# A start lag of eight steps between the two interleaved attention generators

A Trainium2 kernel in Tile, reviewed for correctness before it was run.

## The reference

~~~python
import numpy as np
import jax
import jax.numpy as jnp
def _softmax(x, axis=-1):
    return jax.nn.softmax(x, axis=axis)
def _gelu(x):
    return jax.nn.gelu(x, approximate=True)
def _silu(x):
    return jax.nn.silu(x)
def _sigmoid(x):
    return jax.nn.sigmoid(x)
def _layernorm(x, axis=-1, eps=1e-05):
    m = jnp.mean(x, axis=axis, keepdims=True)
    v = jnp.var(x, axis=axis, keepdims=True)
    return (x - m) / jnp.sqrt(v + eps)
def _scatter_add(tgt, idx, src, axis=0):
    return tgt.at[idx].add(src)
def _segment_sum(src, seg, n):
    return jax.ops.segment_sum(src, seg, n)
kernel_name = 'mk_decoder_preln_d1_seqx_r4_1a9427'
def setup_inputs(seed: int=0):
    np.random.seed(seed)
    _w = jnp.asarray
    def _rec_inputs():
        import jax
        import jax.numpy as jnp
        _rk = jax.random.key(seed)
        x = -0.0002928 + 1 * jax.random.normal(jax.random.fold_in(_rk, 1), (8, 112, 256), jnp.float32)
        _lenS = 112 - jax.random.randint(jax.random.fold_in(_rk, 7), (8,), 0, max(1, 112 // 4) + 1, jnp.int32)
        _lenS2 = 375 - jax.random.randint(jax.random.fold_in(_rk, 8), (8,), 0, max(1, 375 // 4) + 1, jnp.int32)
        _ctx_1024P = jax.random.normal(jax.random.fold_in(_rk, 11), (8, 16, 256), jnp.float32)
        _ctx_1024c = jax.random.dirichlet(jax.random.fold_in(_rk, 511), 0.3 * jnp.ones((16,), jnp.float32), (8, 375))
        _ctx_1024t = jnp.einsum('bsk,bkd->bsd', _ctx_1024c, _ctx_1024P)
        _ctx_1024t = _ctx_1024t * jax.lax.rsqrt(jnp.mean(jnp.square(_ctx_1024t)) + 1e-12) * 0.953939
        ctx_1024 = -1.39393e-06 + 0.999914 * (_ctx_1024t + 0.3 * jax.random.normal(jax.random.fold_in(_rk, 611), (8, 375, 256), jnp.float32))
        _validS = jnp.arange(112)[None, :] < _lenS[:, None]
        _validS2 = jnp.arange(375)[None, :] < _lenS2[:, None]
        _causal = jnp.tril(jnp.ones((112, 112), dtype=bool))
        mask_Bx1xSxS2_ik1 = jnp.where(jnp.broadcast_to(_validS2[:, None, None, :], (8, 1, 112, 375)), 1, 0).astype(jnp.int32)
        return (x, ctx_1024, mask_Bx1xSxS2_ik1)
    x, ctx_1024, mask_Bx1xSxS2_ik1 = _rec_inputs()
    def _L0_attn_setup():
        import jax, jax.numpy as jnp
        import numpy as np
        D_MODEL = 256
        N_HEADS = 16
        D_HEAD = D_MODEL // N_HEADS
        SEQ = 512
        BATCH = 2
        key = jax.random.key(seed)
        ks = jax.random.split(key, 9)
        s = 1.0 / np.sqrt(D_MODEL)
        inp = {'x': jax.random.normal(ks[0], (BATCH, SEQ, D_MODEL), dtype=jnp.float32), 'Wq': jax.random.uniform(ks[1], (D_MODEL, D_MODEL), jnp.float32, -s, s), 'bq': jax.random.uniform(ks[2], (D_MODEL,), jnp.float32, -s, s), 'Wk': jax.random.uniform(ks[3], (D_MODEL, D_MODEL), jnp.float32, -s, s), 'bk': jax.random.uniform(ks[4], (D_MODEL,), jnp.float32, -s, s), 'Wv': jax.random.uniform(ks[5], (D_MODEL, D_MODEL), jnp.float32, -s, s), 'bv': jax.random.uniform(ks[6], (D_MODEL,), jnp.float32, -s, s), 'Wo': jax.random.uniform(ks[7], (D_MODEL, D_MODEL), jnp.float32, -s, s), 'bo': jax.random.uniform(ks[8], (D_MODEL,), jnp.float32, -s, s)}
        return inp
    _L0_attn_all = _L0_attn_setup()
    _L0_attn_in = {k: v for k, v in _L0_attn_all.items() if k in ('Wq', 'bq', 'Wk', 'bk', 'Wv', 'bv', 'Wo', 'bo')}
    del _L0_attn_all
    def _L0_xattn_setup():
        import jax, jax.numpy as jnp
        import numpy as np
        EMBED = 256
        HEADS = 16
        HEAD_DIM = EMBED // HEADS
        key = jax.random.key(seed)
        ks = jax.random.split(key, 10)
        N, S = (2, 512)
        query = jax.random.normal(ks[0], (N, S, EMBED), dtype=jnp.float32)
        key_t = jax.random.normal(ks[1], (N, S, EMBED), dtype=jnp.float32)
        value = jax.random.normal(ks[2], (N, S, EMBED), dtype=jnp.float32)
        mask = jax.random.randint(ks[3], (N, 1, S, S), 0, 2, dtype=jnp.int32)
        s = 1.0 / np.sqrt(HEAD_DIM)
        Wq = jax.random.normal(ks[4], (HEAD_DIM, HEAD_DIM), dtype=jnp.float32) * s
        Wk = jax.random.normal(ks[5], (HEAD_DIM, HEAD_DIM), dtype=jnp.float32) * s
        Wv = jax.random.normal(ks[6], (HEAD_DIM, HEAD_DIM), dtype=jnp.float32) * s
        Wo = jax.random.normal(ks[7], (EMBED, EMBED), dtype=jnp.float32) * (1.0 / np.sqrt(EMBED))
        bo = jnp.zeros((EMBED,), dtype=jnp.float32)
        return {'query': query, 'key': key_t, 'value': value, 'mask': mask, 'Wq': Wq, 'Wk': Wk, 'Wv': Wv, 'Wo': Wo, 'bo': bo}
    _L0_xattn_all = _L0_xattn_setup()
    _L0_xattn_in = {k: v for k, v in _L0_xattn_all.items() if k in ('Wq', 'Wk', 'Wv', 'Wo', 'bo')}
    del _L0_xattn_all
    def _L0_ffn_setup():
        import jax, jax.numpy as jnp
        import numpy as np
        B, S = (2, 256)
        E, TOPK = (8, 2)
        HIDDEN, HEADS, NSLOTS = (256, 4, 64)
        HEAD_K = HIDDEN // HEADS
        HEAD_V = HIDDEN // HEADS
        GATE_NORM = 8.0
        SCALE = 1.0
        EPS = 1e-05
        CHUNK = 64
        CAP = S
        def rms_norm(x, w, eps=EPS):
            y = x * jax.lax.rsqrt(jnp.mean(x * x, axis=-1, keepdims=True) + eps)
            return y * w
        def swish(x):
            return x * jax.nn.sigmoid(x)
        def gsa_chunk(q, k, v, s, g):
            EBH = q.shape[:3]
            T, Dk, Dv, M = (q.shape[3], q.shape[-1], v.shape[-1], s.shape[-1])
            Nc = T // CHUNK
            def to_chunks(x):
                return jnp.moveaxis(x.reshape(EBH + (Nc, CHUNK, x.shape[-1])), 3, 0)
            qc, kc, vc, sc, gc = map(to_chunks, (q, k, v, s, g))
            Gc = jnp.cumsum(gc, axis=-2)
            tril = jnp.tril(jnp.ones((CHUNK, CHUNK), q.dtype))
            hk0 = jnp.zeros(EBH + (Dk, M), q.dtype)
            hv0 = jnp.zeros(EBH + (M, Dv), q.dtype)
            def step(carry, xs):
                hk, hv = carry
                qt, kt, vt, st, Gt = xs
                dec = jnp.exp(Gt)
                s_in = st * jnp.exp(-Gt)
                A = jnp.einsum('ebhik,ebhjk->ebhij', qt, kt) * SCALE * tril
                ok = dec * (jnp.einsum('ebhij,ebhjm->ebhim', A, s_in) + SCALE * jnp.einsum('ebhik,ebhkm->ebhim', qt, hk))
                qv = jax.nn.softmax(ok, axis=-1)
                qvg = qv * dec
                Tm = jnp.einsum('ebhim,ebhjm->ebhij', qvg, s_in) * tril
                ov = jnp.einsum('ebhij,ebhjd->ebhid', Tm, vt) + jnp.einsum('ebhim,ebhmd->ebhid', qvg, hv)
                gl = jnp.exp(Gt[..., -1, :])
                s_rem = st * jnp.exp(Gt[..., -1:, :] - Gt)
                hk = hk * gl[..., None, :] + jnp.einsum('ebhck,ebhcm->ebhkm', kt, s_rem)
                hv = hv * gl[..., :, None] + jnp.einsum('ebhcm,ebhcd->ebhmd', s_rem, vt)
                return ((hk, hv), ov)
            _, ov = jax.lax.scan(step, (hk0, hv0), (qc, kc, vc, sc, Gc))
            return jnp.moveaxis(ov, 0, 3).reshape(EBH + (T, Dv))
        def forward(hidden_states, norm_w, Wg, Wq, Wk, Wv, Wf, gnorm_w, Wo):
            b, s, d = hidden_states.shape
            x = rms_norm(hidden_states, norm_w)
            scores = jax.nn.softmax(jnp.einsum('bsd,ed->bse', x, Wg), axis=-1)
            rw, sel = jax.lax.top_k(scores, TOPK)
            rw = rw / jnp.sum(rw, axis=-1, keepdims=True)
            routing_mask = jax.nn.one_hot(sel, E, dtype=jnp.int32).sum(2)
            s_eff = s * TOPK
            xr = jnp.repeat(x, TOPK, axis=1).reshape(b * s_eff, d)
            batch_idx = jnp.repeat(jnp.arange(b), s_eff)
            combined = batch_idx * E + sel.reshape(-1)
            sorted_indices = jnp.argsort(combined)
            x_sorted = xr[sorted_indices]
            counts = routing_mask.sum(1)
            flat_end = (jnp.cumsum(counts, axis=1) + jnp.arange(b)[:, None] * s_eff).reshape(-1)
            start = jnp.concatenate([jnp.zeros((1,), flat_end.dtype), flat_end[:-1]])
            pos = jnp.arange(CAP)[None, :] + start[:, None]
            trunc = pos + counts.reshape(-1)[:, None] - CAP
            mask = (trunc < flat_end[:, None]) & (trunc >= 0) & (trunc >= start[:, None])
            trunc = jnp.where(mask, trunc, 0)
            xe = x_sorted[trunc.reshape(-1)].reshape(b * E, CAP, d) * mask[..., None]
            xe = xe.reshape(b, E, CAP, d).transpose(1, 0, 2, 3)
            q = jnp.einsum('ebtd,kd->ebtk', xe, Wq).reshape(E, b, CAP, HEADS, HEAD_K)
            k = jnp.einsum('ebtd,ekd->ebtk', xe, Wk).reshape(E, b, CAP, HEADS, HEAD_K)
            v = jnp.einsum('ebtd,ekd->ebtk', xe, Wv).reshape(E, b, CAP, HEADS, HEAD_V)
            f = jnp.einsum('ebtd,ekd->ebtk', xe, Wf).reshape(E, b, CAP, HEADS, NSLOTS)
            g = jax.nn.log_sigmoid(f) / GATE_NORM
            slot = 1.0 - jnp.exp(g)
            q, k = (swish(q), swish(k))
            tr = lambda a: a.transpose(0, 1, 3, 2, 4)
            o = gsa_chunk(tr(q), tr(k), tr(v), tr(slot), tr(g)).transpose(0, 1, 3, 2, 4)
            gathered = o.transpose(1, 0, 2, 3, 4).reshape(b * E * CAP, HEADS, HEAD_V)
            gathered = gathered * mask.reshape(-1)[:, None, None]
            resort = jnp.zeros((b * s_eff, HEADS, HEAD_V), gathered.dtype).at[trunc.reshape(-1)].add(gathered)
            restored = resort[jnp.argsort(sorted_indices)].reshape(b, s, TOPK, HEADS, HEAD_V)
            out = (restored * rw[..., None, None]).sum(2).reshape(b, s, HIDDEN)
            return jnp.einsum('bsd,od->bso', rms_norm(out, gnorm_w), Wo)
        key = jax.random.key(seed)
        ks = jax.random.split(key, 8)
        w = 0.02
        return {'hidden_states': jax.random.normal(ks[0], (B, S, HIDDEN), jnp.float32), 'norm_w': jnp.ones((HIDDEN,), jnp.float32), 'Wg': jax.random.normal(ks[1], (E, HIDDEN), jnp.float32) * w, 'Wq': jax.random.normal(ks[2], (HIDDEN, HIDDEN), jnp.float32) * w, 'Wk': jax.random.normal(ks[3], (E, HIDDEN, HIDDEN), jnp.float32) * w, 'Wv': jax.random.normal(ks[4], (E, HIDDEN, HIDDEN), jnp.float32) * w, 'Wf': jax.random.normal(ks[5], (E, HEADS * NSLOTS, HIDDEN), jnp.float32) * w, 'gnorm_w': jnp.ones((HIDDEN,), jnp.float32), 'Wo': jax.random.normal(ks[6], (HIDDEN, HIDDEN), jnp.float32) * w}
    _L0_ffn_all = _L0_ffn_setup()
    _L0_ffn_in = {k: v for k, v in _L0_ffn_all.items() if k in ('norm_w', 'Wg', 'Wq', 'Wk', 'Wv', 'Wf', 'gnorm_w', 'Wo')}
    del _L0_ffn_all
    return {'x': x, 'ctx_1024': ctx_1024, 'mask_Bx1xSxS2_ik1': mask_Bx1xSxS2_ik1, 'L0_attn_Wq': _L0_attn_in['Wq'], 'L0_attn_bq': _L0_attn_in['bq'], 'L0_attn_Wk': _L0_attn_in['Wk'], 'L0_attn_bk': _L0_attn_in['bk'], 'L0_attn_Wv': _L0_attn_in['Wv'], 'L0_attn_bv': _L0_attn_in['bv'], 'L0_attn_Wo': _L0_attn_in['Wo'], 'L0_attn_bo': _L0_attn_in['bo'], 'L0_xattn_Wq': _L0_xattn_in['Wq'], 'L0_xattn_Wk': _L0_xattn_in['Wk'], 'L0_xattn_Wv': _L0_xattn_in['Wv'], 'L0_xattn_Wo': _L0_xattn_in['Wo'], 'L0_xattn_bo': _L0_xattn_in['bo'], 'L0_ffn_norm_w': _L0_ffn_in['norm_w'], 'L0_ffn_Wg': _L0_ffn_in['Wg'], 'L0_ffn_Wq': _L0_ffn_in['Wq'], 'L0_ffn_Wk': _L0_ffn_in['Wk'], 'L0_ffn_Wv': _L0_ffn_in['Wv'], 'L0_ffn_Wf': _L0_ffn_in['Wf'], 'L0_ffn_gnorm_w': _L0_ffn_in['gnorm_w'], 'L0_ffn_Wo': _L0_ffn_in['Wo']}
def reference(x, ctx_1024, mask_Bx1xSxS2_ik1, L0_attn_Wq, L0_attn_bq, L0_attn_Wk, L0_attn_bk, L0_attn_Wv, L0_attn_bv, L0_attn_Wo, L0_attn_bo, L0_xattn_Wq, L0_xattn_Wk, L0_xattn_Wv, L0_xattn_Wo, L0_xattn_bo, L0_ffn_norm_w, L0_ffn_Wg, L0_ffn_Wq, L0_ffn_Wk, L0_ffn_Wv, L0_ffn_Wf, L0_ffn_gnorm_w, L0_ffn_Wo):
    import jax
    import jax.numpy as jnp
    def _L0_attn_ref(x, Wq, bq, Wk, bk, Wv, bv, Wo, bo):
        import jax, jax.numpy as jnp
        import numpy as np
        D_MODEL = 256
        N_HEADS = 16
        D_HEAD = D_MODEL // N_HEADS
        SEQ = 512
        BATCH = 2
        B, S, D = x.shape
        H, Dh = (N_HEADS, D_HEAD)
        q = (x @ Wq + bq).reshape(B, S, H, Dh).transpose(0, 2, 1, 3)
        k = (x @ Wk + bk).reshape(B, S, H, Dh).transpose(0, 2, 1, 3)
        v = (x @ Wv + bv).reshape(B, S, H, Dh).transpose(0, 2, 1, 3)
        scores = jnp.einsum('bhqd,bhkd->bhqk', q, k) / jnp.sqrt(jnp.float32(Dh))
        causal = jnp.tril(jnp.ones((S, S), dtype=bool))
        scores = jnp.where(causal[None, None], scores, jnp.float32(-jnp.inf))
        attn = jax.nn.softmax(scores, axis=-1)
        h = jnp.einsum('bhqk,bhkd->bhqd', attn, v)
        h = h.transpose(0, 2, 1, 3).reshape(B, S, D)
        return h @ Wo + bo
    def _L0_xattn_ref(query, key, value, mask, Wq, Wk, Wv, Wo, bo):
        import jax, jax.numpy as jnp
        import numpy as np
        EMBED = 256
        HEADS = 16
        HEAD_DIM = EMBED // HEADS
        N, Q, _ = query.shape
        K = key.shape[1]
        q = query.reshape(N, Q, HEADS, HEAD_DIM)
        k = key.reshape(N, K, HEADS, HEAD_DIM)
        v = value.reshape(N, K, HEADS, HEAD_DIM)
        q = jnp.einsum('nqhd,ed->nqhe', q, Wq)
        k = jnp.einsum('nkhd,ed->nkhe', k, Wk)
        v = jnp.einsum('nkhd,ed->nkhe', v, Wv)
        energy = jnp.einsum('nqhd,nkhd->nhqk', q, k)
        energy = jnp.where(mask == 0, jnp.float32(-1e+20), energy)
        attn = jax.nn.softmax(energy / jnp.sqrt(jnp.float32(EMBED)), axis=3)
        out = jnp.einsum('nhqk,nkhd->nqhd', attn, v).reshape(N, Q, EMBED)
        return out @ Wo.T + bo
    def _L0_ffn_ref(hidden_states, norm_w, Wg, Wq, Wk, Wv, Wf, gnorm_w, Wo):
        import jax, jax.numpy as jnp
        import numpy as np
        B, S = (2, 256)
        E, TOPK = (8, 2)
        HIDDEN, HEADS, NSLOTS = (256, 4, 64)
        HEAD_K = HIDDEN // HEADS
        HEAD_V = HIDDEN // HEADS
        GATE_NORM = 8.0
        SCALE = 1.0
        EPS = 1e-05
        CHUNK = 64
        CAP = S
        def rms_norm(x, w, eps=EPS):
            y = x * jax.lax.rsqrt(jnp.mean(x * x, axis=-1, keepdims=True) + eps)
            return y * w
        def swish(x):
            return x * jax.nn.sigmoid(x)
        def gsa_chunk(q, k, v, s, g):
            EBH = q.shape[:3]
            T, Dk, Dv, M = (q.shape[3], q.shape[-1], v.shape[-1], s.shape[-1])
            Nc = T // CHUNK
            def to_chunks(x):
                return jnp.moveaxis(x.reshape(EBH + (Nc, CHUNK, x.shape[-1])), 3, 0)
            qc, kc, vc, sc, gc = map(to_chunks, (q, k, v, s, g))
            Gc = jnp.cumsum(gc, axis=-2)
            tril = jnp.tril(jnp.ones((CHUNK, CHUNK), q.dtype))
            hk0 = jnp.zeros(EBH + (Dk, M), q.dtype)
            hv0 = jnp.zeros(EBH + (M, Dv), q.dtype)
            def step(carry, xs):
                hk, hv = carry
                qt, kt, vt, st, Gt = xs
                dec = jnp.exp(Gt)
                s_in = st * jnp.exp(-Gt)
                A = jnp.einsum('ebhik,ebhjk->ebhij', qt, kt) * SCALE * tril
                ok = dec * (jnp.einsum('ebhij,ebhjm->ebhim', A, s_in) + SCALE * jnp.einsum('ebhik,ebhkm->ebhim', qt, hk))
                qv = jax.nn.softmax(ok, axis=-1)
                qvg = qv * dec
                Tm = jnp.einsum('ebhim,ebhjm->ebhij', qvg, s_in) * tril
                ov = jnp.einsum('ebhij,ebhjd->ebhid', Tm, vt) + jnp.einsum('ebhim,ebhmd->ebhid', qvg, hv)
                gl = jnp.exp(Gt[..., -1, :])
                s_rem = st * jnp.exp(Gt[..., -1:, :] - Gt)
                hk = hk * gl[..., None, :] + jnp.einsum('ebhck,ebhcm->ebhkm', kt, s_rem)
                hv = hv * gl[..., :, None] + jnp.einsum('ebhcm,ebhcd->ebhmd', s_rem, vt)
                return ((hk, hv), ov)
            _, ov = jax.lax.scan(step, (hk0, hv0), (qc, kc, vc, sc, Gc))
            return jnp.moveaxis(ov, 0, 3).reshape(EBH + (T, Dv))
        def forward(hidden_states, norm_w, Wg, Wq, Wk, Wv, Wf, gnorm_w, Wo):
            b, s, d = hidden_states.shape
            x = rms_norm(hidden_states, norm_w)
            scores = jax.nn.softmax(jnp.einsum('bsd,ed->bse', x, Wg), axis=-1)
            rw, sel = jax.lax.top_k(scores, TOPK)
            rw = rw / jnp.sum(rw, axis=-1, keepdims=True)
            routing_mask = jax.nn.one_hot(sel, E, dtype=jnp.int32).sum(2)
            s_eff = s * TOPK
            xr = jnp.repeat(x, TOPK, axis=1).reshape(b * s_eff, d)
            batch_idx = jnp.repeat(jnp.arange(b), s_eff)
            combined = batch_idx * E + sel.reshape(-1)
            sorted_indices = jnp.argsort(combined)
            x_sorted = xr[sorted_indices]
            counts = routing_mask.sum(1)
            flat_end = (jnp.cumsum(counts, axis=1) + jnp.arange(b)[:, None] * s_eff).reshape(-1)
            start = jnp.concatenate([jnp.zeros((1,), flat_end.dtype), flat_end[:-1]])
            pos = jnp.arange(CAP)[None, :] + start[:, None]
            trunc = pos + counts.reshape(-1)[:, None] - CAP
            mask = (trunc < flat_end[:, None]) & (trunc >= 0) & (trunc >= start[:, None])
            trunc = jnp.where(mask, trunc, 0)
            xe = x_sorted[trunc.reshape(-1)].reshape(b * E, CAP, d) * mask[..., None]
            xe = xe.reshape(b, E, CAP, d).transpose(1, 0, 2, 3)
            q = jnp.einsum('ebtd,kd->ebtk', xe, Wq).reshape(E, b, CAP, HEADS, HEAD_K)
            k = jnp.einsum('ebtd,ekd->ebtk', xe, Wk).reshape(E, b, CAP, HEADS, HEAD_K)
            v = jnp.einsum('ebtd,ekd->ebtk', xe, Wv).reshape(E, b, CAP, HEADS, HEAD_V)
            f = jnp.einsum('ebtd,ekd->ebtk', xe, Wf).reshape(E, b, CAP, HEADS, NSLOTS)
            g = jax.nn.log_sigmoid(f) / GATE_NORM
            slot = 1.0 - jnp.exp(g)
            q, k = (swish(q), swish(k))
            tr = lambda a: a.transpose(0, 1, 3, 2, 4)
            o = gsa_chunk(tr(q), tr(k), tr(v), tr(slot), tr(g)).transpose(0, 1, 3, 2, 4)
            gathered = o.transpose(1, 0, 2, 3, 4).reshape(b * E * CAP, HEADS, HEAD_V)
            gathered = gathered * mask.reshape(-1)[:, None, None]
            resort = jnp.zeros((b * s_eff, HEADS, HEAD_V), gathered.dtype).at[trunc.reshape(-1)].add(gathered)
            restored = resort[jnp.argsort(sorted_indices)].reshape(b, s, TOPK, HEADS, HEAD_V)
            out = (restored * rw[..., None, None]).sum(2).reshape(b, s, HIDDEN)
            return jnp.einsum('bsd,od->bso', rms_norm(out, gnorm_w), Wo)
        return forward(hidden_states, norm_w, Wg, Wq, Wk, Wv, Wf, gnorm_w, Wo)
    x = x + _L0_attn_ref(_layernorm(x, axis=-1), L0_attn_Wq, L0_attn_bq, L0_attn_Wk, L0_attn_bk, L0_attn_Wv, L0_attn_bv, L0_attn_Wo, L0_attn_bo)
    x = x + _L0_xattn_ref(_layernorm(x, axis=-1), ctx_1024, ctx_1024, mask_Bx1xSxS2_ik1, L0_xattn_Wq, L0_xattn_Wk, L0_xattn_Wv, L0_xattn_Wo, L0_xattn_bo)
    x = x + _L0_ffn_ref(_layernorm(x, axis=-1), L0_ffn_norm_w, L0_ffn_Wg, L0_ffn_Wq, L0_ffn_Wk, L0_ffn_Wv, L0_ffn_Wf, L0_ffn_gnorm_w, L0_ffn_Wo)
    return x
_drawn_inputs = setup_inputs
def setup_inputs(seed=0):
    import zlib
    import numpy as np
    out = dict(_drawn_inputs(seed))
    spreads = {'L0_xattn_bo': (0.0, 0.1), 'L0_ffn_norm_w': (1.0, 0.2), 'L0_ffn_gnorm_w': (1.0, 0.2)}
    factors = {'L0_attn_bq': 8.0, 'L0_attn_bk': 8.0, 'L0_ffn_Wq': 8.0, 'L0_ffn_Wk': 8.0, 'L0_ffn_Wf': 8.0}
    for name, (base, spread) in spreads.items():
        noise = np.random.default_rng([zlib.crc32(name.encode()), seed]).standard_normal(out[name].shape)
        drawn = base * np.exp(spread * noise) if base else spread * noise
        out[name] = jnp.asarray(drawn.astype(out[name].dtype))
    for name, factor in factors.items():
        out[name] = (out[name] * factor).astype(out[name].dtype)
    return out
~~~

## The kernel before

This version deadlocked:

~~~text
DeadlockException: Deadlock detected!
Tile cx_4380 (needed by I-4381, InstDMACopy from kernel.py::290) is waiting for a slot of tag 'cx' (without tag= or offset=, a tile's tag is its name) of pool 'at' (bufs=1); all of that tag's slots are held by cx_4321.
Tile xb_4377 (needed by I-4378, InstTensorTensor from kernel.py::200) is waiting for a slot of tag 'xb' (without tag= or offset=, a tile's tag is its name) of pool 'at' (bufs=1); all of that tag's slots are held by xb_4318.
Tile cm_4215 (needed by I-4216, InstTensorScalarPtr from kernel.py::467) is waiting for a slot of tag 'cm' (without tag= or offset=, a tile's tag is its name) of pool 'ff' (bufs=2); all of that tag's slots are held by cm_3949, cm_4073.
Tile saz_4067 (needed by I-4068, InstTensorTensor from kernel.py::257) is waiting for a slot of tag 'saz' (without tag= or offset=, a tile's tag is its name) of pool 'at' (bufs=3); all of that tag's slots are held by saz_3930, saz_3943, saz_3989.
Tile pfv_3898 (needed by I-3899, InstMatmult from kernel.py::189) is waiting for a slot of tag 'psc' of pool 'ps' (bufs=4); all of that tag's slots are held by psc2_3820, psc2_3873, psc3_3821, psc3_3874.
If the tiles on a line above must be live at the same time, raise bufs= for their tag or give some of them another tag.
  line 606, in kernel: with tile.TileContext(nc) as tc:
~~~

~~~python
from contextlib import ExitStack
import concourse.bass as bass
import concourse.tile as tile
from concourse import mybir
from concourse.masks import make_identity
from concourse._compat import with_exitstack
F32 = mybir.dt.float32
I32 = mybir.dt.int32
U32 = mybir.dt.uint32
AF = mybir.ActivationFunctionType
ALU = mybir.AluOpType
AX = mybir.AxisListType
B, S, D = 8, 112, 256
S2, T2, NT2 = 375, 125, 3
H, DH = 16, 16
E = 8
FH, FD = 4, 64
P = 128
EPS = 1e-5
HALF = B // 2
DEPTH, EVERY = 4, 2
def interleaved(gens, depth, every=1, oldest_first=False):
    gens, live, since = iter(gens), [], every
    while True:
        if len(live) < depth and (since >= every or not live):
            if (g := next(gens, None)) is not None:
                live.append(g)
                since = 0
        if not live:
            return
        since += 1
        for g in live[:] if oldest_first else live[::-1]:
            if next(g, live) is live:
                live.remove(g)
        yield
@with_exitstack
def decoder_layer(ctx: ExitStack, tc: tile.TileContext, t: dict, out: bass.AP):
    nc = tc.nc
    const = ctx.enter_context(tc.tile_pool(name="const", bufs=1))
    wts = ctx.enter_context(tc.tile_pool(name="wts", bufs=1))
    keep = ctx.enter_context(tc.tile_pool(name="keep", bufs=1))
    at = ctx.enter_context(tc.tile_pool(name="at", bufs=2))
    ff = ctx.enter_context(tc.tile_pool(name="ff", bufs=2))
    ps = ctx.enter_context(tc.tile_pool(name="ps", bufs=4, space=bass.MemoryType.PSUM))
    nc.scalar.preload_act_table_set("natural_log_exp_and_others")
    xs = [keep.tile([S, D], F32, tag=f"x{b}", name=f"x{b}") for b in range(B)]
    nc.sync.dma_start(xs[0], t["x"][0])
    def w2(name, eng, n=D):
        w = wts.tile([P, 2, n], F32, tag=name, name=name)
        eng.dma_start(w, t[name].rearrange("(c p) n -> p c n", p=P))
        return w
    def cols(name):
        c = const.tile([P, 2], F32, tag=name, name=name)
        nc.gpsimd.dma_start(c, t[name])
        return c
    def rows(name):
        r = const.tile([S, D], F32, tag=name, name=name)
        nc.gpsimd.dma_start(r, t[name].partition_broadcast(S))
        return r
    a_wq = w2("a_wq", nc.sync)
    a_wk = w2("a_wk", nc.sync)
    a_wv = w2("a_wv", nc.sync)
    a_bq, a_bk = cols("a_bq"), cols("a_bk")
    a_bv = rows("a_bv")
    a_wo = wts.tile([P, 4, D], F32, tag="a_wo", name="a_wo")
    nc.gpsimd.memset(a_wo, 0.0)
    a_wo_in = t["a_wo"].rearrange("(m t p j) n -> m p j t n", m=2, t=4, p=2)
    for u in range(4):
        nc.sync.dma_start(a_wo[32 * u : 32 * u + DH], a_wo_in[u // 2, u % 2])
    a_bo = rows("a_bo")
    ident = const.tile([P, P], F32, tag="ident", name="ident")
    make_identity(nc, ident)
    one_c = const.tile([P, 1], F32, tag="one_c", name="one_c")
    nc.vector.memset(one_c, 1.0)
    blk2 = const.tile([P, 2], F32, tag="blk2", name="blk2")
    nc.gpsimd.memset(blk2, 1.0)
    nc.gpsimd.affine_select(
        out=blk2, in_=blk2, compare_op=ALU.is_ge, fill=0.0, base=0,
        pattern=[[-64, 2]], channel_multiplier=1,
    )
    nc.gpsimd.affine_select(
        out=blk2, in_=blk2, compare_op=ALU.is_ge, fill=0.0, base=63,
        pattern=[[64, 2]], channel_multiplier=-1,
    )
    pidx = const.tile([P, 1], I32, tag="pidx", name="pidx")
    nc.gpsimd.iota(pidx, pattern=[[0, 1]], base=0, channel_multiplier=1)
    nc.vector.tensor_scalar(pidx, pidx, 4, 1, ALU.logical_shift_right, ALU.bitwise_and)
    par = const.tile([P, 2], F32, tag="par", name="par")
    nc.vector.tensor_copy(par[:, 1:2], pidx)
    nc.vector.tensor_scalar(par[:, 0:1], par[:, 1:2], -1.0, 1.0, ALU.mult, ALU.add)
    vxs = [const.tile([S, H, 2 * DH], F32, tag=f"vxs{i}", name=f"vxs{i}") for i in range(2)]
    vxc = const.tile([T2, NT2, H, 2 * DH], F32, tag="vxc", name="vxc")
    for v in (*vxs, vxc):
        nc.gpsimd.memset(v, 1.0)
    causal = const.tile([S, S], F32, tag="causal", name="causal")
    nc.gpsimd.memset(causal, 0.0)
    nc.gpsimd.affine_select(
        out=causal, in_=causal, compare_op=ALU.is_ge, fill=-1e30, base=0,
        pattern=[[-1, S]], channel_multiplier=1,
    )
    ntri = const.tile([S, S], F32, tag="ntri", name="ntri")
    csum = const.tile([S, S], F32, tag="csum", name="csum")
    for m, on, off in ((ntri, -1.0, 0.0), (csum, 0.5, -0.5)):
        nc.gpsimd.memset(m, on)
        nc.gpsimd.affine_select(
            out=m, in_=m, compare_op=ALU.is_ge, fill=off, base=0,
            pattern=[[1, S]], channel_multiplier=-1,
        )
    iota8 = const.tile([S, E], F32, tag="iota8", name="iota8")
    for e in range(E):
        nc.vector.memset(iota8[:, e : e + 1], float(e))
    bd = {}
    bds = ff.tile([P, 4, P], F32, tag="kT", name="bds")
    nc.gpsimd.memset(bds, 0.0)
    for i, name in enumerate(("c_wq", "c_wk", "c_wv0", "c_wv1")):
        m = bds[:, i, :]
        if name[:-1] == "c_wv":
            p = int(name[-1])
            for r in range(4):
                h = 2 * r + p
                nc.gpsimd.dma_start(
                    m[h * DH : (h + 1) * DH, 32 * r : 32 * r + DH], t["c_wv"]
                )
        else:
            for h in range(8):
                sl = slice(h * DH, (h + 1) * DH)
                nc.gpsimd.dma_start(m[sl, sl], t[name])
        bd[name] = m
    for b in range(1, B):
        nc.sync.dma_start(xs[b], t["x"][b])
    c_wo = ff.tile([P, 2, D], F32, tag="xnT", name="c_wo")
    nc.sync.dma_start(c_wo, t["c_wo"].rearrange("(c p) n -> p c n", p=P))
    c_bo = rows("c_bo")
    f_nw, f_gw = cols("f_nw"), cols("f_gw")
    f_wg = w2("f_wg", nc.sync, E)
    f_wq = w2("f_wq", nc.sync)
    f_wo = w2("f_wo", nc.sync)
    f_wk = wts.tile([P, E, 2, D], F32, tag="f_wk", name="f_wk")
    f_wfv = wts.tile([P, E, 2, 2, D], F32, tag="f_wfv", name="f_wfv")
    def load_expert(e):
        nc.sync.dma_start(f_wk[:, e], t["f_wk"][e].rearrange("(c p) n -> p c n", p=P))
        nc.sync.dma_start(f_wfv[:, e, :, 0], t["f_wf"][e].rearrange("(c p) n -> p c n", p=P))
        nc.sync.dma_start(f_wfv[:, e, :, 1], t["f_wv"][e].rearrange("(c p) n -> p c n", p=P))
    c_m = wts.tile([P, P], F32, tag="c_m", name="c_m")
    pm = ps.tile([P, 512], F32, tag="ps", name="pm")
    nc.tensor.matmul(pm[:, :P], bd["c_wq"], bd["c_wk"], start=True, stop=True)
    nc.vector.tensor_copy(c_m, pm[:, :P])
    c_vo = wts.tile([P, 4, D], F32, tag="c_vo", name="c_vo")
    for u in range(4):
        pm = ps.tile([P, 512], F32, tag="ps", name="pm")
        nc.tensor.matmul(pm[:, :D], bd[f"c_wv{u % 2}"], c_wo[:, u // 2, :], start=True, stop=True)
        nc.vector.tensor_copy(c_vo[:, u, :], pm[:, :D])
    def rsqrt(pool, v, tag):
        ve = pool.tile([S, 1], F32, tag=f"{tag}ve", name=f"{tag}ve")
        y = pool.tile([S, 1], F32, tag=f"{tag}y", name=f"{tag}y")
        w = pool.tile([S, 1], F32, tag=f"{tag}w", name=f"{tag}w")
        r = pool.tile([S, 1], F32, tag=f"{tag}r", name=f"{tag}r")
        nc.vector.tensor_scalar(ve, v, EPS, None, ALU.add)
        nc.scalar.activation(y, ve, AF.Ln)
        nc.scalar.activation(y, y, AF.Exp, scale=-0.5)
        nc.vector.scalar_tensor_tensor(w, y, y, ve, ALU.mult, ALU.mult)
        nc.vector.tensor_scalar(w, w, -0.5, 1.5, ALU.mult, ALU.add)
        nc.vector.tensor_tensor(r, y, w, ALU.mult)
        return r
    def moments(pool, x, tag):
        st = pool.tile([S, 6], F32, tag=f"{tag}st", name=f"{tag}st")
        mv = pool.tile([S, 2], F32, tag=f"{tag}mv", name=f"{tag}mv")
        nc.vector.bn_stats(st, x)
        nc.vector.bn_aggr(mv, st)
        return mv
    def transposed(pool, src, tag, scale=None, dst=None, bufs=2):
        pt = ps.tile([P, 512], F32, tag="ps", name=f"pt_{tag}")
        for c in range(2):
            nc.tensor.transpose(
                pt[:, c * S : (c + 1) * S], src[:, c * P : (c + 1) * P], ident[:S, :S]
            )
        if dst is None:
            dst = pool.tile([P, 2, S], F32, tag=tag, name=tag, bufs=bufs)
        if scale is None:
            nc.scalar.copy(dst, pt[:, : 2 * S].rearrange("p (c s) -> p c s", c=2))
        else:
            for c in range(2):
                nc.vector.tensor_scalar(
                    dst[:, c, :], pt[:, c * S : (c + 1) * S], scale[:, c : c + 1], None, ALU.mult
                )
        return dst
    def proj(psum_ap, lhs, rhs):
        for c in range(2):
            nc.tensor.matmul(psum_ap, lhs(c), rhs(c), start=(c == 0), stop=(c == 1))
    def normalised(po, oT):
        rs = at.tile([P, S], F32, tag="rs", name="rs")
        nc.vector.stream_shuffle(rs, po[:, :S], [DH] * 32)
        nc.vector.reciprocal(rs, rs)
        nc.vector.tensor_tensor(oT, po[:, :S], rs, ALU.mult)
    def attn_out(oT, w, xin, bias):
        py = ps.tile([P, 512], F32, tag="ps", name="py")
        for u in range(4):
            nc.tensor.matmul(py[:S, :D], oT[:, u, :], w[:, u, :], start=(u == 0), stop=(u == 3))
        xb = at.tile([S, D], F32, tag="xb", name="xb", bufs=1)
        nc.gpsimd.tensor_tensor(xb, xin, bias, ALU.add)
        nc.vector.tensor_tensor(xin, py[:S, :D], xb, ALU.add)
    def normed_T(pool, x, tag):
        mv = moments(pool, x, tag)
        r = rsqrt(pool, mv[:, 1:2], tag)
        u = pool.tile([S, D], F32, tag=f"{tag}u", name=f"{tag}u", bufs=1)
        nc.vector.tensor_scalar(u, x, mv[:, 0:1], r, ALU.subtract, ALU.mult)
        return transposed(pool, u, f"{tag}T")
    def self_attention(b):
        x = xs[b]
        hT = normed_T(at, x, "ln")
        pq = ps.tile([P, 512], F32, tag="ps", name="pq")
        for m in range(2):
            proj(pq[:, m * S : (m + 1) * S], lambda c: a_wq[:, c, m * P : (m + 1) * P], lambda c: hT[:, c, :])
        qx = at.tile([P, 2, 2, S], F32, tag="qx", name="qx")
        for m in range(2):
            nc.vector.scalar_tensor_tensor(
                qx[:, m],
                pq[:, m * S : (m + 1) * S].unsqueeze(1).to_broadcast([P, 2, S]),
                a_bq[:, m : m + 1],
                par.unsqueeze(2).to_broadcast([P, 2, S]),
                ALU.add,
                ALU.mult,
            )
        pk = ps.tile([P, 512], F32, tag="ps", name="pk")
        for m in range(2):
            proj(pk[:, m * S : (m + 1) * S], lambda c: a_wk[:, c, m * P : (m + 1) * P], lambda c: hT[:, c, :])
        kT = at.tile([P, 2, S], F32, tag="kT", name="kT")
        for m in range(2):
            nc.vector.tensor_scalar(
                kT[:, m, :], pk[:, m * S : (m + 1) * S], a_bk[:, m : m + 1], None, ALU.add
            )
        pv = ps.tile([P, 512], F32, tag="ps", name="pv")
        proj(pv[:S, :D], lambda c: hT[:, c, :], lambda c: a_wv[:, c, :])
        vx = vxs[b % 2]
        nc.vector.tensor_tensor(
            vx[:, :, :DH],
            pv[:S, :D].rearrange("p (h d) -> p h d", h=H),
            a_bv.rearrange("p (h d) -> p h d", h=H),
            ALU.add,
        )
        yield
        psc = [ps.tile([P, 512], F32, tag="psc", name=f"psc{r}") for r in range(4)]
        for u in range(4):
            for r in range(4):
                rows_ = slice(32 * r, 32 * r + 32)
                nc.tensor.matmul(
                    psc[r][:S, u * S : (u + 1) * S],
                    qx[rows_, u // 2, u % 2, :],
                    kT[rows_, u // 2, :],
                    start=True,
                    stop=True,
                )
        yield
        oT = at.tile([P, 4, S], F32, tag="oT", name="oT")
        def bank(r):
            z = at.tile([S, 4, S], F32, tag="saz", name="saz", bufs=3)
            nc.vector.tensor_tensor(
                z,
                psc[r][:S, : 4 * S].rearrange("p (u s) -> p u s", u=4),
                causal.unsqueeze(1).to_broadcast([S, 4, S]),
                ALU.add,
            )
            mx = at.tile([S, 4], F32, tag="samx", name="samx", bufs=3)
            nc.vector.tensor_reduce(mx, z, AX.X, ALU.max)
            nc.gpsimd.tensor_tensor(z, z, mx.unsqueeze(2).to_broadcast([S, 4, S]), ALU.subtract)
            zf = z.rearrange("p u s -> p (u s)")
            nc.scalar.activation(zf, zf, AF.Exp, scale=0.25)
            yield
            pe = ps.tile([P, 512], F32, tag="ps", name="pe")
            for u in range(4):
                nc.tensor.transpose(pe[:S, u * S : (u + 1) * S], z[:, u, :], ident[:S, :S])
            eT = at.tile([S, 4, S], F32, tag="eT", name="eT")
            nc.vector.tensor_copy(eT, pe[:S, : 4 * S].rearrange("p (h s) -> p h s", h=4))
            yield
            po = ps.tile([P, 512], F32, tag="ps", name="po")
            for u in range(4):
                nc.tensor.matmul(
                    po[32 * u : 32 * u + 32, :S],
                    vx[:, 8 * (u // 2) + 2 * r + u % 2, :],
                    eT[:, u, :],
                    start=True,
                    stop=True,
                )
            normalised(po, oT[:, r, :])
        yield from interleaved((bank(r) for r in range(4)), 2, oldest_first=True)
        attn_out(oT, a_wo, x, a_bo)
    def cross_attention(b):
        x = xs[b]
        cx = at.tile([T2, NT2, D], F32, tag="cx", name="cx", bufs=1)
        nc.sync.dma_start(cx, t["ctx"][b].rearrange("(n p) d -> p n d", p=T2))
        vx = vxc
        nc.gpsimd.tensor_copy(
            vx[:, :, :, :DH], cx.rearrange("p n (h d) -> p n h d", h=H)
        )
        mi = at.tile([S, S2], I32, tag="mi", name="mi", bufs=1)
        nc.sync.dma_start(mi, t["mask"][b])
        mb = at.tile([S, S2], F32, tag="mb", name="mb")
        nc.vector.tensor_scalar(mb, mi, 0.0, -1e20, ALU.is_equal, ALU.mult)
        cT = at.tile([P, 2, S2], F32, tag="cT", name="cT")
        for m in range(2):
            pc = ps.tile([P, 512], F32, tag="ps", name="pc")
            for n in range(NT2):
                nc.tensor.transpose(
                    pc[:, n * T2 : (n + 1) * T2], cx[:, n, m * P : (m + 1) * P], ident[:T2, :T2]
                )
            nc.scalar.copy(cT[:, m, :], pc[:, :S2])
        yield
        hT = normed_T(at, x, "ln")
        pq = ps.tile([P, 512], F32, tag="ps", name="pq")
        for m in range(2):
            nc.tensor.matmul(pq[:, m * S : (m + 1) * S], c_m, hT[:, m, :], start=True, stop=True)
        qx = at.tile([P, 2, 2, S], F32, tag="qx", name="qx")
        nc.vector.tensor_tensor(
            qx,
            pq[:, : 2 * S].rearrange("p (m s) -> p m s", m=2).unsqueeze(2).to_broadcast([P, 2, 2, S]),
            par.unsqueeze(1).unsqueeze(3).to_broadcast([P, 2, 2, S]),
            ALU.mult,
        )
        yield
        oT = at.tile([P, 4, S], F32, tag="oT", name="oT")
        def unit(u):
            psc = [ps.tile([P, 512], F32, tag="psc", name=f"cpsc{r}") for r in range(4)]
            for r in range(4):
                rows_ = slice(32 * r, 32 * r + 32)
                nc.tensor.matmul(
                    psc[r][:S, :S2], qx[rows_, u // 2, u % 2, :], cT[rows_, u // 2, :],
                    start=True, stop=True,
                )
            nm = at.tile([S, 4], F32, tag="nm", name="nm")
            zs = []
            for r in range(4):
                z = at.tile([S, S2], F32, tag="caz", name="caz", bufs=5)
                nc.vector.tensor_tensor_reduce(
                    z, psc[r][:S, :S2], mb, -1.0 / 16.0, 3e38, ALU.add, ALU.min, nm[:, r : r + 1]
                )
                nc.scalar.activation(z, z, AF.Exp, bias=nm[:, r : r + 1], scale=-1.0)
                zs.append(z)
            yield
            eTs = []
            for r in range(4):
                eT = at.tile([T2, NT2, S], F32, tag="ceT", name="ceT", bufs=6)
                eTs.append(eT)
                pe = ps.tile([P, 512], F32, tag="ps", name="pe")
                for n in range(NT2):
                    nc.tensor.transpose(
                        pe[:T2, n * S : (n + 1) * S], zs[r][:, n * T2 : (n + 1) * T2], ident[:S, :S]
                    )
                src = pe[:T2, : NT2 * S].rearrange("p (n s) -> p n s", n=NT2)
                if r % 2:
                    nc.scalar.copy(eT, src)
                else:
                    nc.vector.tensor_copy(eT, src)
            yield
            po = ps.tile([P, 512], F32, tag="ps", name="cpo")
            for n in range(NT2):
                for r in range(4):
                    nc.tensor.matmul(
                        po[32 * r : 32 * r + 32, :S],
                        vx[:, n, 8 * (u // 2) + 2 * r + u % 2, :],
                        eTs[r][:, n, :],
                        start=(n == 0),
                        stop=(n == NT2 - 1),
                    )
            normalised(po, oT[:, u, :])
        yield from interleaved((unit(u) for u in range(4)), 2, oldest_first=True)
        attn_out(oT, c_vo, x, c_bo)
    def log_sigmoid(src, p, n, tag, bufs=2):
        a = ff.tile([p, n], F32, tag=f"{tag}a", name=f"{tag}a", bufs=bufs)
        nc.scalar.activation(a, src, AF.Abs)
        nc.scalar.activation(a, a, AF.Exp, scale=-1.0)
        nc.scalar.activation(a, a, AF.Ln, bias=one_c[:p])
        nc.vector.scalar_tensor_tensor(a, src, 0.0, a, ALU.min, ALU.subtract)
        return a
    def route(b, xnT):
        pl = ps.tile([P, 512], F32, tag="ps", name="pl")
        proj(pl[:S, :E], lambda c: xnT(c), lambda c: f_wg[:, c, :])
        def small(name, n=E, dt=F32):
            return ff.tile([S, n], dt, tag=name, name=name)
        nmx, sm = small("nmx", 1), small("sm", 1)
        nc.vector.tensor_reduce(nmx, pl[:S, :E], AX.X, ALU.max, negate=True)
        s = small("s")
        nc.scalar.activation(s, pl[:S, :E], AF.Exp, bias=nmx, accum_out=sm)
        nc.vector.reciprocal(sm, sm)
        nc.vector.tensor_scalar(s, s, sm, None, ALU.mult)
        m8, i8, if8 = small("m8"), small("i8", E, U32), small("if8", 2)
        nc.vector.max(m8, s)
        nc.vector.max_index(i8, m8, s)
        nc.vector.tensor_copy(if8, i8[:, 0:2])
        sel = small("sel")
        nc.vector.tensor_scalar(sel, iota8, if8[:, 0:1], None, ALU.is_equal)
        nc.vector.scalar_tensor_tensor(sel, iota8, if8[:, 1:2], sel, ALU.is_equal, ALU.add)
        den = small("den", 1)
        nc.vector.tensor_tensor(den, m8[:, 0:1], m8[:, 1:2], ALU.add)
        nc.vector.reciprocal(den, den)
        rw = keep.tile([S, E], F32, tag=f"rw{b}", name=f"rw{b}")
        nc.vector.scalar_tensor_tensor(rw, s, den, sel, ALU.mult, ALU.mult)
        sel8 = keep.tile([S, E], F32, tag=f"sel8{b}", name=f"sel8{b}")
        nc.vector.tensor_scalar(sel8, sel, 0.125, None, ALU.mult)
        return rw, sel8
    def ffn_half(hf):
        bs = range(hf * HALF, (hf + 1) * HALF)
        N = HALF * S
        xnT = ff.tile([P, 2, N], F32, tag="xnT", name=f"xnT{hf}")
        rws, qxs, accs = {}, {}, {}
        for i, b in enumerate(bs):
            tok = slice(i * S, (i + 1) * S)
            mv = moments(ff, xs[b], "fl")
            r = rsqrt(ff, mv[:, 1:2], "fl")
            ms = ff.tile([S, 1], F32, tag="ms", name="ms")
            nc.vector.scalar_tensor_tensor(ms, r, r, mv[:, 1:2], ALU.mult, ALU.mult)
            r2 = rsqrt(ff, ms, "fm")
            nc.vector.tensor_tensor(r2, r, r2, ALU.mult)
            u = ff.tile([S, D], F32, tag="fu", name="fu")
            nc.vector.tensor_scalar(u, xs[b], mv[:, 0:1], r2, ALU.subtract, ALU.mult)
            transposed(ff, u, "fuT", scale=f_nw, dst=xnT[:, :, tok])
            rws[b] = route(b, lambda c: xnT[:, c, tok])
            yield
        def swish_T(w, m, name):
            pk = ps.tile([P, 512], F32, tag="psc", name=name)
            proj(pk[:, :N], lambda c: w(c, m), lambda c: xnT[:, c, :])
            sg = log_sigmoid(pk[:, :N], P, N, "k")
            nc.scalar.activation(sg, sg, AF.Exp)
            return pk[:, :N], sg
        qall = ff.tile([P, 2, N], F32, tag="kT", name=f"qall{hf}")
        for m in range(2):
            pk, sg = swish_T(lambda c, m: f_wq[:, c, m * P : (m + 1) * P], m, "pfq")
            nc.vector.tensor_tensor(qall[:, m, :], pk, sg, ALU.mult)
        for i, b in enumerate(bs):
            q = keep.tile([P, 2, 2, S], F32, tag=f"qx{i}", name=f"qx{b}")
            for m in range(2):
                nc.gpsimd.tensor_tensor(
                    q[:, m],
                    qall[:, m, i * S : (i + 1) * S].unsqueeze(1).to_broadcast([P, 2, S]),
                    blk2.unsqueeze(2).to_broadcast([P, 2, S]),
                    ALU.mult,
                )
            qxs[b] = q
            accs[b] = keep.tile([S, D], F32, tag=f"acc{i}", name=f"acc{b}")
        yield
        def keys(e):
            kT = ff.tile([P, 2, N], F32, tag="kT", name=f"kT{hf}_{e}")
            for m in range(2):
                pk, sg = swish_T(lambda c, m: f_wk[:, e, c, m * P : (m + 1) * P], m, "pfk")
                nc.vector.tensor_tensor(kT[:, m, :], pk, sg, ALU.mult)
            return kT
        def units():
            kT = keys(0)
            for e in range(E):
                cur = kT
                for i, b in enumerate(bs):
                    tok = slice(i * S, (i + 1) * S)
                    yield slots(b, e, xnT[:, :, tok], cur[:, :, tok], qxs[b], *rws[b], accs[b])
                    if i == 1 and e + 1 < E:
                        kT = keys(e + 1)
        yield from interleaved(units(), DEPTH, EVERY)
        for b in bs:
            ffn_out(b, accs[b])
            yield
    def slots(b, e, xnT, kT, qx, rw, sel8, acc):
        pfv = ps.tile([P, 512], F32, tag="psc", name="pfv")
        proj(pfv[:S, :], lambda c: xnT[:, c, :], lambda c: f_wfv[:, e, c].rearrange("p k n -> p (k n)"))
        ls = log_sigmoid(pfv[:S, :D], S, D, "f")
        v = ff.tile([S, D], F32, tag="fv", name="fv", bufs=DEPTH)
        nc.scalar.copy(v, pfv[:S, D:])
        yield
        cm = ff.tile([S, S], F32, tag="cm", name="cm")
        nc.gpsimd.tensor_scalar(cm, csum, sel8[:, e : e + 1], 1.0, ALU.mult, ALU.mult)
        pg = ps.tile([P, 512], F32, tag="ps", name="pg")
        nc.tensor.matmul(pg[:S, :D], cm, ls, start=True, stop=True)
        dec = ff.tile([S, D], F32, tag="dec", name="dec", bufs=3)
        nc.scalar.activation(dec, pg[:S, :D], AF.Exp)
        inv = ff.tile([S, D], F32, tag="inv", name="inv")
        nc.scalar.activation(inv, pg[:S, :D], AF.Exp, scale=-1.0)
        nc.scalar.activation(ls, ls, AF.Exp, scale=sel8[:, e : e + 1])
        sn = ff.tile([S, D], F32, tag="sn", name="sn", bufs=3)
        nc.vector.scalar_tensor_tensor(sn, ls, 1.0, inv, ALU.subtract, ALU.mult)
        yield
        sT = transposed(ff, sn, "sT", bufs=3)
        def masked_products(name, lhs, rhs):
            pp = ps.tile([P, 512], F32, tag="ps", name=f"p{name}")
            for m in range(2):
                nc.tensor.matmul(
                    pp[:S, m * 2 * S : (m + 1) * 2 * S],
                    lhs(m),
                    rhs[:, m].rearrange("p r s -> p (r s)"),
                    start=True,
                    stop=True,
                )
            r = ff.tile([S, FH, S], F32, tag="prod", name=name, bufs=3)
            nc.vector.tensor_tensor(
                r,
                pp[:S, : FH * S].rearrange("p (h s) -> p h s", h=FH),
                ntri.unsqueeze(1).to_broadcast([S, FH, S]),
                ALU.mult,
            )
            return r
        def apply(name, w, vals):
            po = ps.tile([P, 512], F32, tag="ps", name=name)
            for h in range(FH):
                hs = slice(h * FD, (h + 1) * FD)
                nc.tensor.matmul(po[:S, hs], w[:, h, :], vals[:, hs], start=True, stop=True)
            return po[:S, :D]
        aT = masked_products("aT", lambda m: kT[:, m, :], qx)
        yield
        pok = apply("pok", aT, sn)
        ok = ff.tile([S, FH, FD], F32, tag="ok", name="ok")
        okf = ok.rearrange("p h m -> p (h m)")
        nc.vector.tensor_tensor(okf, pok, dec, ALU.mult)
        mx = ff.tile([S, FH], F32, tag="mx", name="mx")
        nc.vector.tensor_reduce(mx, ok, AX.X, ALU.max)
        nc.gpsimd.tensor_tensor(ok, ok, mx.unsqueeze(2).to_broadcast([S, FH, FD]), ALU.subtract)
        nc.scalar.activation(okf, okf, AF.Exp)
        yield
        fac = ff.tile([S, FH], F32, tag="fac", name="fac")
        nc.vector.tensor_reduce(fac, ok, AX.X, ALU.add)
        nc.vector.reciprocal(fac, fac)
        qg = ff.tile([S, FH, FD], F32, tag="qg", name="qg", bufs=2)
        qgf = qg.rearrange("p h m -> p (h m)")
        nc.gpsimd.tensor_tensor(qgf, okf, dec, ALU.mult)
        nc.gpsimd.tensor_tensor(qg, qg, fac.unsqueeze(2).to_broadcast([S, FH, FD]), ALU.mult)
        yield
        pt = ps.tile([P, 512], F32, tag="ps", name="ptq")
        for m in range(2):
            nc.tensor.transpose(pt[:, m * S : (m + 1) * S], qgf[:, m * P : (m + 1) * P], ident[:S, :S])
        qgx = ff.tile([P, 2, 2, S], F32, tag="qgx", name="qgx", bufs=2)
        nc.vector.tensor_tensor(
            qgx,
            pt[:, : 2 * S].rearrange("p (m s) -> p m s", m=2).unsqueeze(2).to_broadcast([P, 2, 2, S]),
            blk2.unsqueeze(1).unsqueeze(3).to_broadcast([P, 2, 2, S]),
            ALU.mult,
        )
        yield
        tT = masked_products("tT", lambda m: sT[:, m, :], qgx)
        yield
        pov = apply("pov", tT, v)
        we = rw[:, e : e + 1]
        if e == 0:
            nc.vector.tensor_scalar(acc, pov, we, None, ALU.mult)
        else:
            nc.vector.scalar_tensor_tensor(acc, pov, we, acc, ALU.mult, ALU.add)
    def ffn_out(b, acc):
        mv = moments(ff, acc, "go")
        ms = ff.tile([S, 1], F32, tag="ms", name="ms")
        nc.vector.scalar_tensor_tensor(ms, mv[:, 0:1], mv[:, 0:1], mv[:, 1:2], ALU.mult, ALU.add)
        r = rsqrt(ff, ms, "go")
        y = ff.tile([S, D], F32, tag="fu", name="y")
        nc.vector.tensor_scalar(y, acc, r, None, ALU.mult)
        yT = transposed(ff, y, "yT", scale=f_gw, bufs=1)
        py = ps.tile([P, 512], F32, tag="ps", name="pfy")
        proj(py[:S, :D], lambda c: yT[:, c, :], lambda c: f_wo[:, c, :])
        o = ff.tile([S, D], F32, tag="fv", name="fo", bufs=DEPTH)
        nc.vector.tensor_tensor(o, py[:S, :D], xs[b], ALU.add)
        nc.sync.dma_start(out[b], o)
    def attention(b):
        yield from self_attention(b)
        yield from cross_attention(b)
        if b < 2:
            for e in range(b * 4, b * 4 + 4):
                load_expert(e)
    def run(gen):
        for _ in gen:
            pass
    run(interleaved((attention(b) for b in range(HALF)), 2))
    second = interleaved((attention(b) for b in range(HALF, B)), 2)
    run(interleaved([second, ffn_half(0)], 2))
    run(ffn_half(1))
def kernel(**inputs):
    import numpy as np
    import concourse.bacc as bacc
    from concourse.bass_utils import run_bass_kernel_spmd
    i = {k: np.asarray(v) for k, v in inputs.items()}
    column = lambda v: v.reshape(2, P).T
    arrays = {
        "x": i["x"],
        "ctx": i["ctx_1024"],
        "mask": i["mask_Bx1xSxS2_ik1"].reshape(B, S, S2),
        "a_wq": i["L0_attn_Wq"],
        "a_wk": i["L0_attn_Wk"],
        "a_wv": i["L0_attn_Wv"],
        "a_wo": i["L0_attn_Wo"],
        "a_bq": column(i["L0_attn_bq"]),
        "a_bk": column(i["L0_attn_bk"]),
        "a_bv": i["L0_attn_bv"],
        "a_bo": i["L0_attn_bo"],
        "c_wq": i["L0_xattn_Wq"],
        "c_wk": i["L0_xattn_Wk"],
        "c_wv": i["L0_xattn_Wv"],
        "c_wo": i["L0_xattn_Wo"].T,
        "c_bo": i["L0_xattn_bo"],
        "f_nw": column(i["L0_ffn_norm_w"]),
        "f_wg": i["L0_ffn_Wg"].T,
        "f_wq": i["L0_ffn_Wq"].T,
        "f_wk": i["L0_ffn_Wk"].transpose(0, 2, 1),
        "f_wv": i["L0_ffn_Wv"].transpose(0, 2, 1),
        "f_wf": i["L0_ffn_Wf"].transpose(0, 2, 1),
        "f_gw": column(i["L0_ffn_gnorm_w"]),
        "f_wo": i["L0_ffn_Wo"].T,
    }
    arrays = {k: np.ascontiguousarray(v) for k, v in arrays.items()}
    nc = bacc.Bacc("TRN2", target_bir_lowering=False, num_devices=1)
    args = {
        k: nc.dram_tensor(f"in_{k}", v.shape, mybir.dt.from_np(v.dtype), kind="ExternalInput").ap()
        for k, v in arrays.items()
    }
    out = nc.dram_tensor("out_0", (B, S, D), F32, kind="ExternalOutput").ap()
    with tile.TileContext(nc) as tc:
        decoder_layer(tc, args, out)
    r = run_bass_kernel_spmd(nc, [{f"in_{k}": v for k, v in arrays.items()}], core_ids=[0])
    return r.results[0]["out_0"]
~~~

## The change

Two batches' attentions run interleaved, and the previous version started the second one step behind the first, so two self-attentions competed for the `psc` and `saz` slots together with the FFN's `pfv`. The change passes `LAG = 8` as `every` to both attention `interleaved` calls. The second batch's self-attention should then run beside the first batch's cross-attention. Only one self-attention then holds score banks at a time, while the FFN of the first half still overlaps the attentions of the second half.

~~~diff
--- before.py
+++ after.py
@@ -18,8 +18,9 @@
 P = 128
 EPS = 1e-5
 HALF = B // 2
 DEPTH, EVERY = 4, 2
+LAG = 8
 def interleaved(gens, depth, every=1, oldest_first=False):
     gens, live, since = iter(gens), [], every
     while True:
         if len(live) < depth and (since >= every or not live):
@@ -559,10 +560,10 @@
                 load_expert(e)
     def run(gen):
         for _ in gen:
             pass
-    run(interleaved((attention(b) for b in range(HALF)), 2))
-    second = interleaved((attention(b) for b in range(HALF, B)), 2)
+    run(interleaved((attention(b) for b in range(HALF)), 2, LAG))
+    second = interleaved((attention(b) for b in range(HALF, B)), 2, LAG)
     run(interleaved([second, ffn_half(0)], 2))
     run(ffn_half(1))
 def kernel(**inputs):
     import numpy as np
~~~

## The check

The check is the build for the chip, then a run in the instruction-level simulator with its race detector on. The run must end, and the outputs must be finite and agree with the reference within bounds. The ways it can end:

A. it passes
B. a data race: two accesses to the same memory (SBUF, PSUM or DRAM) that nothing orders
C. a semaphore race: a wait that different increments can meet, or an increment or clear that is not ordered with a wait and can change what the wait sees
D. deadlock or hang: instructions wait on each other for ever, whether the build finds the cycle, the simulator stops, or the run times out
E. NaN or inf turns up in an output or on the way
F. wrong values: finite, but they differ from the reference by more than the check allows
G. a read of memory that was never written or still holds another tile's data, or an access out of bounds
H. the build refuses the kernel: no space, an operand or instruction that the hardware rules do not allow, or a check of the builder such as low-precision accumulation
I. the chip stops the program with an error

## The review, before the run

**Step table.** One `attention(b)` takes 19 `next` calls:
- Step 1 is the projections and step 2 the four `psc` tiles. Steps 3–9 are the banks; `bank(0..3)` drain their `psc` tile in steps 3, 4, 6 and 7.
- Step 10 is the self `attn_out` plus the start of `cross_attention`, including the copy into `vxc`. Step 11 is `qx`.
- Steps 12–18 are the units; the third segments of units 0–3 fall in steps 14, 15, 17 and 18. Step 19 is the last `attn_out`.

With `every=8` the second generator joins at iteration 9. It runs step k−8 in iteration k, while the first runs step k. When the first ends at 19, the third joins at 20 (11 behind the second), and the fourth at 28 (8 behind the third).

**Slots of `psc` (4), the old deadlock.** The old cycle had four steps:
- `pfv` waited for the `psc2`/`psc3` of two self-attentions.
- Those waited for `saz` slots.
- `saz` waited for the `pe` transposes, which queue in `ps` behind `pg`.
- `pg` waited for `pfv`.

Now only one self-attention is in its banks at a time, and its first three `z` tiles fit `saz` (bufs=3) without any transpose. The tight places in the second phase:
- Iteration 11: `pfk`, `pfk`, `pfv` are traced while batch 5 holds all four slots. `bank(0)`'s first add needs no `ps` tile and frees one.
- Iteration 12: cross unit 0 wants four slots with two free. Each `tensor_tensor_reduce` frees one, and `caz` has five.
- Iteration 21: batch 6 takes all four before batch 5's unit 1. Batch 6's `bank(0)` can run ahead.

Each place has a valid order, so the deadlock looks cured.

**Other pools.** `cx`, `mi` and `xb` (bufs=1) are written and released within one step. `mb`, `cT`, `qx` and `oT` never exceed two live tiles. `fv` holds four units, and `sT` holds three. The eight PSUM tiles of `ps` and `psc` are one 2 KiB bank each, which fills the eight banks that the Trainium skill's PSUM page gives.

**`vxc`, the least trusted place.** `vxs` has two copies chosen by `b % 2`, but `vx = vxc` is one constant tile for every batch. It is written in step 10:

`nc.gpsimd.tensor_copy(vx[:, :, :, :DH], ...)`

It is last read in step 18, by unit 3's `vx[:, n, 8 * (u // 2) + 2 * r + u % 2, :]`. The distance from write to last read is exactly 8, equal to the lag. In iteration 18 the second batch is at step 10 and the first at step 18.

The outer `interleaved` leaves `oldest_first=False`, so it walks `live[::-1]` and the newer generator goes first. Batch 1's copy is therefore recorded before batch 0's unit 3 reads. Dependencies follow recorded order: the copy waits for units 0–2, and unit 3 then waits for the copy. That is properly synchronised, so there is no race, but unit 3 multiplies batch 0's weights by batch 1's context.

The affected heads are 9, 11, 13 and 15. The pair 2/3 meets in iteration 37 with the same order, and 4/5 and 6/7 repeat it in the second phase. The pair 1/2 is safe, because batch 1 ends at 27 and batch 2 writes at 29. Batches 0, 2, 4 and 6 therefore carry wrong values in four of sixteen heads.

**Size.** The context's token mean is roughly 0.5 rms. A wrong batch gives about 0.7 of error in 64 of 256 columns. Through `c_vo` (Wo entries about 1/16) that is roughly 0.3 rms on `x`, and it can also flip the expert routing. This is far outside rounding.

**NaN and unwritten reads.** `vxc` is memset to 1.0 and its ones columns are never overwritten. So the denominators stay sound, and the other batch's context is finite.

**Numerics and operands** are otherwise unchanged by this diff.

Chances: A 4%, B 1%, C 1%, D 8%, E 1%, F 82%, G 1%, H 1%, I 1%.

Forecast: F.

## The result

The version gave wrong values.

~~~text
output 0 (8, 112, 256): relative error 2.803e-01 (under 2e-2 is asked for); farthest at (2, 101, 37): 0.4576089680194855 for -1.7006124258041382
~~~

## The repair

A later version passed the same check. Against the failing version:

~~~diff
--- before.py
+++ after.py
@@ -90,8 +90,8 @@
     nc.vector.tensor_copy(par[:, 1:2], pidx)
     nc.vector.tensor_scalar(par[:, 0:1], par[:, 1:2], -1.0, 1.0, ALU.mult, ALU.add)
     vxs = [const.tile([S, H, 2 * DH], F32, tag=f"vxs{i}", name=f"vxs{i}") for i in range(2)]
-    vxc = const.tile([T2, NT2, H, 2 * DH], F32, tag="vxc", name="vxc")
-    for v in (*vxs, vxc):
+    vxc = [const.tile([T2, NT2, H, 2 * DH], F32, tag=f"vxc{i}", name=f"vxc{i}") for i in range(2)]
+    for v in vxs + vxc:
         nc.gpsimd.memset(v, 1.0)
     causal = const.tile([S, S], F32, tag="causal", name="causal")
     nc.gpsimd.memset(causal, 0.0)
@@ -254,7 +254,7 @@
         yield
         oT = at.tile([P, 4, S], F32, tag="oT", name="oT")
         def bank(r):
-            z = at.tile([S, 4, S], F32, tag="saz", name="saz", bufs=3)
+            z = at.tile([S, 4, S], F32, tag="saz", name="saz")
             nc.vector.tensor_tensor(
                 z,
                 psc[r][:S, : 4 * S].rearrange("p (u s) -> p u s", u=4),
@@ -289,7 +289,7 @@
         x = xs[b]
         cx = at.tile([T2, NT2, D], F32, tag="cx", name="cx", bufs=1)
         nc.sync.dma_start(cx, t["ctx"][b].rearrange("(n p) d -> p n d", p=T2))
-        vx = vxc
+        vx = vxc[b % 2]
         nc.gpsimd.tensor_copy(
             vx[:, :, :, :DH], cx.rearrange("p n (h d) -> p n h d", h=H)
         )
@@ -339,7 +339,7 @@
             yield
             eTs = []
             for r in range(4):
-                eT = at.tile([T2, NT2, S], F32, tag="ceT", name="ceT", bufs=6)
+                eT = at.tile([T2, NT2, S], F32, tag="ceT", name="ceT", bufs=5)
                 eTs.append(eT)
                 pe = ps.tile([P, 512], F32, tag="ps", name="pe")
                 for n in range(NT2):
~~~

## Which parts matter

Each of these was run through the same check:

- only the part of the repair at lines 257 to 257 (from `z = at.tile([S, 4, S], F32, tag="saz", name="saz", bufs=3)`) of the failing version: gave wrong values, as before
- only the part of the repair at lines 292 to 292 (from `vx = vxc`) of the failing version: was refused by the build ("IndexError: too many indices for AP: access pattern is 3-dimensional, but 4 were indexed /   line 562, in run: for _ in gen: /   line 34, in interleaved: if next(g, live) is live:")
- only the part of the repair at lines 342 to 342 (from `eT = at.tile([T2, NT2, S], F32, tag="ceT", name="ceT", bufs=6)`) of the failing version: gave wrong values, as before
- the repair without its part at lines 93 to 94 (from `vxc = const.tile([T2, NT2, H, 2 * DH], F32, tag="vxc", name="vxc")`) of the failing version: was refused by the build ("IndexError: too many indices for AP: access pattern is 3-dimensional, but 4 were indexed /   line 562, in run: for _ in gen: /   line 34, in interleaved: if next(g, live) is live:")
- the repair without its part at lines 257 to 257 (from `z = at.tile([S, 4, S], F32, tag="saz", name="saz", bufs=3)`) of the failing version: was refused by the build ("ValueError: Not enough space for pool "ff" with 52.3125 kb per partition, max_allocated=0 in MemoryType.SB. There was 50.84375 kb per partition left /   Pool allocated at kernel.py:44 /   line 608, in kernel: decoder_layer(tc, args, out)")
- the repair without its part at lines 342 to 342 (from `eT = at.tile([T2, NT2, S], F32, tag="ceT", name="ceT", bufs=6)`) of the failing version: was refused by the build ("ValueError: Not enough space for pool "ff" with 52.3125 kb per partition, max_allocated=0 in MemoryType.SB. There was 51.28125 kb per partition left /   Pool allocated at kernel.py:44 /   line 608, in kernel: decoder_layer(tc, args, out)")

## Why

**The fault.** One tile, `vxc`, holds the value operand of cross-attention for every batch, through `vx = vxc`. Two batches' cross-attentions overlap in recorded order, and the later one overwrites the tile before the earlier one has finished reading it.

**Steps.** One `attention(b)` takes 19 `next` calls.
- Step 10 holds the self `attn_out` and the first part of `cross_attention`, including `nc.gpsimd.tensor_copy(vx[:, :, :, :DH], ...)`.
- The last segments of units 0 to 3, which read `vx`, fall in steps 14, 15, 17 and 18.

With `LAG = 8` the second generator joins at iteration 9 and runs step k−8 in iteration k. In iteration 18 batch 1 is at step 10, its copy, and batch 0 is at step 18, unit 3's matmuls.

**Order within the iteration.** The outer call leaves `oldest_first=False`, so `live[::-1]` advances the newer generator first. Batch 1's copy is recorded ahead of batch 0's unit 3. The framework orders accesses as recorded: the copy waits for units 0 to 2, and unit 3 waits for the copy. Nothing is unordered, so the race detector has nothing to report.

Unit 3 of batch 0 then multiplies its own weights with batch 1's context. By `8 * (u // 2) + 2 * r + u % 2` these are heads 9, 11, 13 and 15.

**Other pairs.** Batch 2 starts at iteration 20, after batch 1 has reached step 11. Its copy comes at iteration 29, after batch 1 ended at 27, so that pair is safe. Batch 3 starts at iteration 28. In iteration 37 its copy precedes batch 2's unit 3. The second phase repeats this for 4/5 and 6/7. The message puts the farthest element at `(2, 101, 37)`, in batch 2, one of the four batches this predicts.

**The version before.** Its lag of one would have recorded batch 1's copy in iteration 11, before any of batch 0's units. Its build stopped at the deadlock, so that never became visible. The new lag shrank an existing hazard to one unit; it did not create it.

**The repair.** Lines 93 to 94 make two copies of `vxc`, and line 292 takes `vx = vxc[b % 2]`. The two batches in flight always differ in parity, so neither overwrites the other. By the step table, batch 2 writes copy 0 ten iterations after batch 0 ended. This is a cure. Line 292 needs lines 93 to 94: both runs that had it without them were refused with the `IndexError`, since `vxc[b % 2]` on a single tile drops a dimension. Lines 93 to 94 without line 292 were not run; there `vx` would be a list, which `vx[:, :, :, :DH]` cannot index.

**The lines that only make room.** `saz` going from 3 to 2 buffers and `ceT` from 6 to 5 have nothing to do with the values: each alone gave wrong values as before. They help pay for the second `vxc`, 3·16·32·4 bytes, or 6 KiB per partition.
- One `saz` slot is 1.75 KiB and one `ceT` slot is 1.3125 KiB.
- Both refusals agree: 50.84375 + 1.75 = 51.28125 + 1.3125 = 52.59375 KiB left, against the 52.3125 that `ff` needs.

**Not settled.** The `vxc` lines were not run without the two buffer cuts; by these sums the build would refuse them. The message names one element, so the errors in batches 0, 4 and 6 and the correctness of the odd batches are inferred. `LAG = 9` would put the copy one iteration after unit 3, and `oldest_first=True` on the outer calls would put it after unit 3 within the same iteration; neither was run.

## On a chip

Yes: the overwrite is part of the recorded instruction order and is properly synchronised, so a chip would compute the same wrong heads and raise no error. This rests on the code; no chip run is shown.

## The review in hindsight

The review forecast F with the right cause. The step that decided it was counting "The distance from write to last read is exactly 8, equal to the lag" and then settling the tie by `live[::-1]`: "the newer generator goes first". It also separated this from a race by noting that the copy and unit 3 are ordered by record. The pairs it listed include batch 2, where the message puts the farthest element. Its view that the deadlock looks cured held: the run ended.

One real gap is that it treats the hazard only under the new lag. The same counting with the old lag of one puts the copy before every unit, so the earlier version carried a larger form of the fault behind its deadlock. The size estimate rests on an unchecked figure ("The context's token mean is roughly 0.5 rms") and on attention weights flat enough for that mean to stand for the attention output. The letter did not depend on it.

## What to carry to other kernels

When a change alters how generators are interleaved, list every tile allocated once outside them, and compare the distance from its write to its last read with the lag. If the two are equal, the order within one iteration decides. The framework orders an overwrite recorded too early like any other access, so the race detector stays silent; here the values showed it. Before adding a second copy, add up the space: here it fitted only after two other tags each gave up a buffer.
